# A change to a kernel

A Trainium2 kernel in raw Bass. Each change is traced through the code before it is run; then its result is given, and at the end why.

## The inputs

From the reference program:

~~~python
kernel_name = 'mk_prb_d1_jaxref_r8_5e9536'
~~~

The reference program's inputs, by name, type and shape:

~~~text
L0_attn_x: float32 [8, 512, 256]
L0_attn_W_cq: float32 [256, 128]
L0_attn_q_scale: float32 [128]
L0_attn_W_dq_nope: float32 [128, 2048]
L0_attn_W_dq_rope: float32 [128, 1024]
L0_attn_W_ckv: float32 [256, 64]
L0_attn_kv_scale: float32 [64]
L0_attn_W_dk_nope: float32 [64, 2048]
L0_attn_W_dv: float32 [64, 2048]
L0_attn_W_krope: float32 [256, 64]
L0_attn_W_o: float32 [2048, 256]
L0_ffn_gate_w: float32 [256, 32]
L0_ffn_wg: float32 [32, 256, 96]
L0_ffn_wu: float32 [32, 256, 96]
L0_ffn_wd: float32 [32, 96, 256]
L0_ffn_sg: float32 [256, 192]
L0_ffn_su: float32 [256, 192]
L0_ffn_sd: float32 [192, 256]
~~~

## The kernel

This version passes the check below. Parts that the changes do not touch are left out, as marked.

~~~python
from contextlib import ExitStack
import concourse.bass as bass
from concourse import mybir
F32 = mybir.dt.float32
F32R = mybir.dt.float32r
BF16 = mybir.dt.bfloat16
I32 = mybir.dt.int32
U8 = mybir.dt.uint8
ALU = mybir.AluOpType
ACT = mybir.ActivationFunctionType
AX = mybir.AxisListType
P = 128
B, S, H = 8, 512, 256
TT = S // P
KC = H // P
NH, NOPE, ROPE, VD = 16, 128, 64, 128
HALF = ROPE // 2
QR, KVR = 128, 64
NP_ = NH // 2
NE, FE, FSH, TOPK = 32, 96, 192, 6
HALFK = TOPK // 2
SC = -(-FSH // P)
NT = B * TT
HB = B // 2
GT = NT // 2
NTILE = NT * TOPK + NE
# ... lines 27 to 38 left out
Q_ORDER = [3, 2, 1, 0]
SWAP = [(i + 16) % 32 for i in range(32)]
def split(dve, act, hi, lo, src, hi_sem, hi_value, lo_sem, hi_inc=1):
    if act is not None:
        act.activation(hi, src, ACT.Copy).then_inc(hi_sem, hi_inc)
# ... lines 44 to 46 left out
def product3(pe, out, lhs, rhs, first, last, **kw):
    (lh, ll), (rh, rl) = lhs, rhs
    pe.matmul(out, lh, rh, start=first, stop=False, **kw)
    pe.matmul(out, lh, rl, start=False, stop=False, **kw)
    return pe.matmul(out, ll, rh, start=False, stop=last, **kw)
def build(nc, x, wc, wqr, nopeT, dkT, dvT, wo, qscale, kvscale, rope, route_row, tile_no, wgu, wd, sgu, sd, out):
    with ExitStack() as top:
        def sem(name):
            return top.enter_context(nc.semaphore(name))
# ... lines 56 to 68 left out
        def sb(name, shape, dt=F32):
            return top.enter_context(nc.sbuf_tensor(name, shape, dt))
# ... lines 71 to 74 left out
        ident = sb("ident", [P, P])
        owner = sb("owner", [2, P], U8)
        mask = sb("mask_add", [P, S])
        done = HeadsDone(sem)
        weights = ExpertWeights(nc, top, sem)
        owner_stored = sem("owner_stored")
        ps = top.enter_context(nc.psum_tensor("ps", [P, 8, 512], F32))
        with ExitStack() as ctx:
            attention(nc, ctx, sem, x, wc, wqr, nopeT, dkT, dvT, wo, qscale, kvscale, rope, route_row, tile_no, sgu, sd,
                      xn_dram, base_dram, nqt_dram, nkv_dram, kt_dram, wq_dram, wvo_dram, rope_dram, sorted_x, tile_expert,
                      comb, slot_of, slot_top, slot_no, ident, owner, owner_stored, mask, done, ps, weights, wgu, wd)
        with ExitStack() as ctx:
            last = LastHeads(nc, ctx, sem)
            experts(nc, sem, last, rope_dram, nqt_dram, kt_dram, nkv_dram, wq_dram, wvo_dram, done,
                    wgu, wd, sorted_x, sorted_y, ident, ps, weights)
            heads_last(nc, ctx, sem, last, mask, nqt_dram, nkv_dram, base_dram, sorted_y,
                       slot_no, ident, done, ps, out, weights)
def attention(nc, ctx, sem, x, wc, wqr, nopeT, dkT, dvT, wo, qscale, kvscale, rope, route_row, tile_no, sgu, sd,
              xn_dram, base_dram, nqt_dram, nkv_dram, kt_dram, wq_dram, wvo_dram, rope_dram, sorted_x, tile_expert,
# ... lines 94 to 99 stand in the diff
    rope_t = sb("rope_t", [P, 2, S])
    minus_half = sb("minus_half", [P, 2 * TT])
    nqt = [sb(f"f_nqt{i}", [P, 2, S], F32R) for i in range(2)]
    nkv = [sb(f"f_nkv{i}", [P, TT, KVR]) for i in range(2)]
    x_res = sb("f_x_res", [P, TT, H])
# ... lines 105 to 109 left out
    sd_sb = latents(nc.sbuf_tensor("sd_sb", [P, SC, H], F32))
    XBUF = 3
    x_in = [latents(nc.sbuf_tensor(f"x_in{i}", [P, TT, H], F32)) for i in range(XBUF)]
# ... lines 113 to 122 left out
    loaded = sem("weights_loaded")
# ... lines 124 to 131 left out
    with ExitStack() as pctx:
# ... lines 133 to 144 left out
        with nc.Block() as block:
            @block.sync
            def _(sp):
# ... lines 148 to 153 left out
                sp.dma_start(wc_sb[:], wc).then_inc(loaded, 16)
                sp.dma_start(rope_sb[:], rope).then_inc(table_loaded, 16)
                for chunk, at, first, n in ((0, 0, 0, P), (1, 0, FSH, P), (2, 0, P, FSH - P), (2, FSH - P, FSH + P, FSH - P)):
                    sp.dma_start(sgu_sb[:, :, chunk, at:at + n], sgu[:, :, first:first + n]).then_inc(loaded, 16)
                sp.dma_start(sd_sb[:, 0, :], sd[:, 0, :]).then_inc(loaded, 16)
                sp.dma_start(sd_sb[FSH - P:P, 1, :], sd[0:FSH - P, 1, :]).then_inc(loaded, 16)
                sp.dma_start(kvs_bc[:], kvscale.rearrange("(a r) -> a r", a=1).to_broadcast([P, KVR]))\
                  .then_inc(loaded, 16)
                sp.dma_start(route_c[:], route_row.to_broadcast([P, NSTEP + NE * NE])).then_inc(loaded, 16)
                sp.dma_start(tile_c[:], tile_no).then_inc(loaded, 16)
# ... lines 164 to 169 left out
                sp.wait_ge(loaded, 10 * 16)
                sp.wait_ge(table_loaded, 16)
            @block.gpsimd
            def _(pool):
                pool.memset(ident[:], 0.0).then_inc(consts_ready, 1)
                pool.memset(mask[:], 0.0).then_inc(consts_ready, 1)
# ... lines 176 to 213 left out
            def _(dve):
# ... lines 215 to 217 left out
                for h in range(2):
                    for a in range(2):
                        dve.tensor_scalar(by_quad[:, :, h, :, a, :], halves[:, :, h, a, :, :], qs[:, 0:1], SCALE,
                                          ALU.mult, ALU.mult).then_inc(prep_dve, 1)
                dve.wait_ge(absorbed, 1)
                dve.tensor_scalar(wq_f[:, :, 0, :].rearrange("p n (h r) -> p n h r", h=2),
                                  absorbed_ps.rearrange("p (n h) r -> p n h r", h=2), qs[:, 0:1], SCALE,
                                  ALU.mult, ALU.mult).then_inc(prep_dve, 1)
                dve.wait_ge(prep_dve, 5)
                split(dve, None, wq_s[0][:], wq_s[1][:], wq_f[:], prep_hi, 1, prep_lo)
                dve.wait_ge(absorbed, 2)
                split(dve, None, wvo_s[0][:], wvo_s[1][:], wvo_ps, prep_hi, 2, prep_lo)
# ... lines 230 to 233 left out
                    for h in range(2):
                        for a in range(2):
                            dve.tensor_copy(to[:, :, h, :, a, :], of[:, :, a, :, :]).then_inc(table_spread, 1)
    with lctx:
# ... lines 238 to 244 stand in the diff
            xn_dram, base_dram, nqt_dram, nkv_dram, kt_dram, tile_expert, zeros, zero_part, zeros_stored, EARLY,
            route_c, tile_c, earlier, every, slot_of, slot_top, slot_no, owner, owner_stored, f_nqt, f_nkv, x_res, done, weights):
    def sb(name, shape, dt=F32):
        return ctx.enter_context(nc.sbuf_tensor(name, shape, dt))
    room_a, room_b, room_c = weights.rooms()
# ... lines 250 to 254 left out
    xn = room_b.sb("xn", [P, TT, H])
    xnt = [room_a.sb(f"xnt{i}", [P, KC, S]) for i in range(2)]
    hidden = room_a.sb("sh_hidden", [P, SC, S])
    at = room_a.sb("sh_at", [P, SC, S])
# ... lines 259 to 269 left out
    nkv = room_c.sb("nkv_out", [P, TT, KVR])
    nqt = room_b.sb("nqt_out", [P, 2, S], F32R)
# ... lines 272 to 280 left out
    mask = sb("mask", [P, NT, NE], BF16)
# ... lines 282 to 324 left out
    with nc.Block() as block:
        @block.sync
        def _(sp):
# ... lines 328 to 335 left out
            def store_latents(i):
                sp.wait_ge(nq_lo, i + 1)
                sp.dma_start(nqt_dram[i], nqt[:].bitcast(F32)).then_inc(nq_stored, 16)
# ... lines 339 to 341 left out
            def body(i, j):
# ... lines 343 to 354 left out
                sp.dma_start(nkv_dram[i], nkv[:]).then_inc(nkv_stored, 16)
# ... lines 356 to 361 left out
            for i in range(2):
                sp.dma_start(f_nqt[i][:].bitcast(F32), nqt_dram[0]).then_inc(done.nqt_loaded[i], 16)
            for i in range(2):
                sp.dma_start(f_nkv[i][:], nkv_dram[0]).then_inc(done.nkv_loaded[i], 16)
            sp.dma_start(x_res[:], base_t[0]).then_inc(done.xres_loaded, 16)
# ... lines 367 to 524 left out
        def _(dve):
# ... lines 526 to 561 left out
            def latents(i):
# ... lines 563 to 574 left out
                for a in range(2):
                    part = slice(a * HALF, (a + 1) * HALF)
# ... lines 577 to 642 left out
            def routes():
                steps = [0]
                def chain(ins):
                    steps[0] += 1
                    ins.then_inc(route_chain, 1)
                    dve.wait_ge(route_chain, steps[0])
# ... lines 649 to 687 left out
    def sb(self, name, shape, dt=F32):
        size = 4
        for n in shape[1:]:
            size *= n
        assert self.at + size <= self.end, name
        tensor = self.nc.alloc_sbuf_tensor_at(name, shape, dt, offset=self.at)
        self.at += size
        return tensor
class ExpertWeights:
    CHUNKS = 8
    EACH = NE // CHUNKS
# ... lines 699 to 701 left out
    def __init__(self, nc, ctx, sem):
        size = KC * self.UP + self.DOWN
        ctx.enter_context(nc.sbuf_tensor("expert_region", [P, size // 4], F32))
# ... lines 705 to 723 left out
    def load_chunk(self, sp, n, wgu, wd):
        part = slice(n * self.EACH, (n + 1) * self.EACH)
        for kc in range(KC):
            sp.dma_start(self.wgu[kc][:, part, :], wgu[:, kc, part, :]).then_inc(self.chunk_loaded[n], 16)
        sp.dma_start(self.wd[:, part, :], wd[:, part, :]).then_inc(self.chunk_loaded[n], 16)
# ... lines 729 to 735 left out
class HeadsDone:
    def __init__(self, sem):
        self.nqt_loaded = [sem(f"nqt_loaded{i}") for i in range(2)]
        self.nkv_loaded = [sem(f"nkv_loaded{i}") for i in range(2)]
        self.xres_loaded = sem("xres_loaded")
        self.q_ready, self.q_abs, self.q_rope, self.q_done = sem("q_ready"), sem("q_abs"), sem("q_rope"), sem("q_done")
        self.q_turned, self.norms_turned, self.norms_copied = sem("q_turned"), sem("norms_turned"), sem("norms_copied")
        self.s_ready, self.max_ready, self.exp_done = sem("s_ready"), sem("max_ready"), sem("exp_done")
        self.rinv_ready, self.spread_ready = sem("rinv_ready"), sem("spread_ready")
# ... lines 745 to 751 stand in the diff
        return ctx.enter_context(nc.sbuf_tensor(name, shape, dt))
    room_a, room_b, room_c = weights.rooms()
# ... lines 754 to 760 stand in the diff
    carrier = sb("f_carrier", [P, ROWS])
    qa = room_c.sb("f_qa", [P, S])
    qb = sb("f_qb", [P, S])
    qt = [[room_b.sb(f"f_qt{i}{j}", [P, S]) for j in range(2)] for i in range(2)]
# ... lines 765 to 767 left out
    spread = sb("f_spread", [P, 2, TT, 2, KVR])
    one = sb("f_one", [P, 1])
    prob = room_a.sb("f_prob", [P, 2, TT, S])
    pt = room_b.sb("f_pt", [P, 2, PT_W])
    norms = room_c.sb("f_norms", [P, S])
    lat = room_c.sb("f_lat", [P, 2, S])
    lat_s = [room_c.sb("f_lat_hi", [P, NP_, S], F32R), sb("f_lat_lo", [P, NP_, S], F32R)]
    q_ps = [ps[:, 0, :], ps[:, 1, :]]
# ... lines 776 to 780 left out
    nqt_loaded, nkv_loaded, xres_loaded = done.nqt_loaded, done.nkv_loaded, done.xres_loaded
    q_ready, q_abs, q_rope, q_done = done.q_ready, done.q_abs, done.q_rope, done.q_done
    q_turned, norms_turned, norms_copied = done.q_turned, done.norms_turned, done.norms_copied
    s_ready, max_ready, exp_done = done.s_ready, done.max_ready, done.exp_done
# ... lines 785 to 827 left out
    with nc.Block() as block:
        @block.sync
        def _(sp):
# ... lines 831 to 833 left out
            def during(b):
                sp.wait_ge(q_ready, 2 * (NP_ * b + QUART))
                sp.dma_start(nqt[0][:].bitcast(F32), nqt_dram[b + 1]).then_inc(nqt_loaded[0], 16)
                sp.wait_ge(pv_ready, NP_ * b + QUART)
                sp.dma_start(nkv[0][:], nkv_dram[b + 1]).then_inc(nkv_loaded[0], 16)
                sp.wait_ge(q_ready, 2 * (NP_ * b + NP_))
                sp.dma_start(nqt[1][:].bitcast(F32), nqt_dram[b + 1]).then_inc(nqt_loaded[1], 16)
                sp.wait_ge(res_added, 4 * b + 2)
                sp.dma_start(x_res[:], base_t[b + 1]).then_inc(xres_loaded, 16)
                sp.wait_ge(pv_ready, NP_ * b + NP_)
                sp.dma_start(nkv[1][:], nkv_dram[b + 1]).then_inc(nkv_loaded[1], 16)
                sp.wait_ge(res_added, 4 * b + 4)
                sp.dma_start(base_dram[bass.ds(TT * b, TT)].rearrange("t p h -> p t h"), res[:]).then_inc(res_stored, 16)
# ... lines 847 to 850 left out
            for k in range(2):
                sp.dma_start(wq_dram[k], wq_s[k][:].bitcast(F32)).then_inc(kept, 16)
                sp.dma_start(wvo_dram[k], wvo_s[k][:].bitcast(F32)).then_inc(kept, 16)
            sp.dma_start(rope_dram, rope_t[:]).then_inc(kept, 16)
# ... lines 855 to 863 left out
            sp.dma_start(base_dram[TT * (HB - 1):TT * HB].rearrange("t p h -> p t h"), res[:]).then_inc(res_stored, 16)
        @block.gpsimd
        def _(pool):
# ... lines 867 to 883 left out
            def spread_inverses(b, p):
                pool.wait_ge(rinv_ready, NP_ * b + p + 1)
                pool.tensor_tensor(spread[:, p % 2], rinv[:, p % 2].rearrange("p i t -> p t i").unsqueeze(3)
                                   .to_broadcast([P, TT, 2, KVR]),
                                   one[:].unsqueeze(2).unsqueeze(3).to_broadcast([P, TT, 2, KVR]), ALU.mult)                    .then_inc(spread_ready, 1)
# ... lines 889 to 904 left out
        def _(pe):
            def queries(b, p, after_piece=None):
                if not (b == 0 and p == 0):
                    pe.wait_ge(q_abs, NH * b + 2 * p)
                    pe.wait_ge(q_rope, NP_ * b + p)
                if NP_ * b + p > 2:
                    pe.wait_ge(norms_copied, NP_ * b + p - 2)
                if p % QUART == 0:
                    pe.wait_ge(nqt_loaded[p // QUART], 16 * b + 16)
                for part in range(2):
                    if part == 1 and after_piece is not None:
                        pe.wait_ge(res_added, after_piece)
                    product3(pe, q_ps[part], [w[:, p, part, :] for w in wq_s],
                             [nqt[p // QUART][:, i, :] for i in range(2)], True, True).then_inc(q_ready, 1)
# ... lines 919 to 998 left out
        def _(act):
            def queries_latent(b, p):
                act.wait_ge(q_ready, 2 * (NP_ * b + p) + 1)
                for i in range(2):
                    act.activation(qt[p % 2][i][0:KVR, :], q_ps[0][i * KVR:(i + 1) * KVR, :], ACT.Copy).then_inc(q_abs, 1)
            def exps(b, g, k):
                qt = Q_ORDER[k]
# ... lines 1006 to 1010 left out
            def turned(b, g):
                act.wait_ge(pt_ready, NH * b + g + 1)
                act.activation(pt[:, g % 2, 512:PT_W], pt_ps[:, 512:PT_W], ACT.Copy).then_inc(pt_act, 1)
            def copy_norms(b, p):
                act.wait_ge(norms_turned, NP_ * b + p + 1)
                act.wait_ge(lat_normed, NP_ * b + p)
                act.activation(norms[:], norms_ps, ACT.Copy).then_inc(norms_copied, 1)
            def latent_hi(b, q):
                act.wait_ge(lat_normed, NP_ * b + q + 1)
                act.activation(lat_s[0][:, q, :], lat[:, q % 2, :], ACT.Copy).then_inc(lat_hi, 1)
            def step(bt, g):
                p, par = divmod(g, 2)
                nxt = bt.next_pair(p)
                if g < NH and par == 0:
# ... lines 1025 to 1027 left out
                    act.dma_start(xn_row[t % ROWS][:, 0:H], xn_dram[t]).then_inc(row_loaded[t % ROWS], 16)
# ... lines 1029 to 1049 left out
        def _(dve):
            def queries_rope(b, p):
                dve.wait_ge(q_ready, 2 * (NP_ * b + p) + 2)
                dve.stream_shuffle(qb[:], q_ps[1], SWAP)
                dve.tensor_tensor(qa[:], q_ps[1], rope_t[:, 0, :], ALU.mult).then_inc(q_rope, 1)
                dve.wait_ge(q_rope, NP_ * b + p + 1)
                dve.tensor_tensor(qb[:], qb[:], rope_t[:, 1, :], ALU.mult).then_inc(q_done, 1)
            def queries_sum(b, p, i):
                dve.wait_ge(q_done, NP_ * b + p + 1)
                rows = slice(i * ROPE, (i + 1) * ROPE)
                dve.tensor_tensor(qt[p % 2][i][KVR:P, :], qa[rows, :], qb[rows, :], ALU.add).then_inc(q_turned, 1)
            def maxima(b, g, k):
                qt = Q_ORDER[k]
# ... lines 1063 to 1067 left out
                dve.tensor_tensor_reduce(prob[:, i, qt, 0:w], s_ps[k % 2][:, 0:w], mask[:, S - w:S], -1.0, -MASKED,
                                         ALU.add, ALU.min, negmax[:, i, qt:qt + 1]).then_inc(max_ready, 1)
# ... lines 1070 to 1075 left out
            def latent_norm(b, p):
# ... lines 1077 to 1080 left out
                dve.tensor_tensor(lat[:, p % 2, :], o_ps, norms[:], ALU.mult).then_inc(lat_normed, 1)
            def residual(b, rnd, tp):
# ... lines 1083 to 1090 left out
                dve.tensor_tensor(tiles, acc_ps, base, ALU.add).then_inc(res_added, 1)
# ... lines 1092 to 1127 left out
            queries_rope(0, 0)
            queries_sum(0, 0, 0)
# ... lines 1130 to 1132 left out
def heads_last(nc, ctx, sem, last, mask, nqt_dram, nkv_dram, base_dram, sorted_y,
               slot_no, ident, done, ps, out, weights):
    def sb(name, shape, dt=F32):
        return ctx.enter_context(nc.sbuf_tensor(name, shape, dt))
    room = weights.whole()
    QUART = NP_ // 2
    NSUM = 4
    GROUP = NH // 2
    res = room.sb("l_res", [P, TT, H])
# ... lines 1142 to 1150 stand in the diff
    spread = sb("l_spread", [P, 2, TT, 2, KVR])
    prob = room.sb("l_prob", [P, 2, TT, S])
    pt = room.sb("l_pt", [P, 2, PT_W])
    norms = room.sb("l_norms", [P, S])
    lat = room.sb("l_lat", [P, 2, S])
    lat_s = [room.sb("l_lat_hi", [P, NP_, S], F32R), room.sb("l_lat_lo", [P, NP_, S], F32R)]
    q_ps = [ps[:, 0, :], ps[:, 1, :]]
    s_ps = [ps[:, 2, :], ps[:, 3, :]]
    norms_ps = ps[:, 0, :]
    pt_ps = ps[:, 4:7, :].rearrange("p b n -> p (b n)")
    o_ps = ps[:, 7, :]
    acc_ps = ps[:, 1, :].rearrange("p (t n) -> p t n", t=2)
    nqt_loaded, nkv_loaded = done.nqt_loaded, done.nkv_loaded
    q_ready, q_abs, q_rope, q_done = done.q_ready, done.q_abs, done.q_rope, done.q_done
    q_turned, norms_turned, norms_copied = done.q_turned, done.norms_turned, done.norms_copied
    s_ready, max_ready, exp_done = done.s_ready, done.max_ready, done.exp_done
# ... lines 1167 to 1171 left out
    base_loaded = [sem(f"sums_base{i}") for i in range(NSUM)]
    sums_stored = [sem(f"sums_stored{i}") for i in range(NSUM)]
# ... lines 1174 to 1177 left out
    class Batches:
# ... lines 1179 to 1188 left out
        def group(self, g):
            n, step = divmod(NH * (self.now - HB) + g, GROUP)
            return (n, step) if 0 <= n < len(GROUPS) else (None, step)
# ... lines 1192 to 1214 left out
    with nc.Block() as block:
        @block.sync
        def _(sp):
            def store_out(b):
                sp.wait_ge(res_added, 4 * b + 4)
                sp.dma_start(out_t[b], res[:]).then_inc(res_stored, 16)
            def during(b):
                sp.wait_ge(q_ready, 2 * (NP_ * b + QUART))
                sp.dma_start(nqt[0][:].bitcast(F32), nqt_dram[b + 1]).then_inc(nqt_loaded[0], 16)
                sp.wait_ge(pv_ready, NP_ * b + QUART)
                sp.dma_start(nkv[0][:], nkv_dram[b + 1]).then_inc(nkv_loaded[0], 16)
                sp.wait_ge(q_ready, 2 * (NP_ * b + NP_))
                sp.dma_start(nqt[1][:].bitcast(F32), nqt_dram[b + 1]).then_inc(nqt_loaded[1], 16)
                sp.wait_ge(pv_ready, NP_ * b + NP_)
                sp.dma_start(nkv[1][:], nkv_dram[b + 1]).then_inc(nkv_loaded[1], 16)
# ... lines 1230 to 1234 left out
            for buf in range(1, NSUM, 2):
                sp.wait_ge(sums_stored[buf], 16 * (len(GROUPS) // NSUM))
        @block.gpsimd
        def _(pool):
            def gather(n, m):
                k, t = divmod(m, TT)
                chain = gathered[n % 2][t]
                if k == 0 and t == 0:
                    pool.wait_ge(base_loaded[n % NSUM], 16 * (n // NSUM) + 16)
                if n >= 2 or k > 0:
                    pool.wait_ge(chain, 16 * (TOPK * (n // 2) + k))
                pool.indirect_dma_start(sums[n % NSUM][:, t, :], None, sorted_y,
                                        bass.IndirectOffsetOnAxis(ap=slot_no[:, TT * GROUPS[n] + t, k:k + 1], axis=0),
                                        compute_op=ALU.add).then_inc(chain, 16)
            def step(bt, g):
                n, at = bt.group(g)
# ... lines 1251 to 1256 stand in the diff
            def queries(b, p, after_piece=None):
                if not (b == 0 and p == 0):
                    pe.wait_ge(q_abs, NH * b + 2 * p)
                    pe.wait_ge(q_rope, NP_ * b + p)
                if NP_ * b + p > 2:
# ... lines 1262 to 1269 stand in the diff
                    product3(pe, q_ps[part], [w[:, p, part, :] for w in wq_s],
                             [nqt[p // QUART][:, i, :] for i in range(2)], True, True).then_inc(q_ready, 1)
            def scores(b, g, k):
                n = Q_ORDER[k]
                if k == 0:
                    pe.wait_ge(q_turned, NH * b + g + 1)
                    pe.wait_ge(q_abs, NH * b + g + 1)
# ... lines 1277 to 1279 left out
                mm = pe.matmul(s_ps[k % 2][:, 0:w], qt[g // 2 % 2][g % 2][:, n * P:w], kt[b - HB][:, 0:w], start=True, stop=True)
                mm.then_inc(s_ready, 1)
            def turn_norms(b, p):
                pe.wait_ge(q_abs, min(NH * b + 2 * p + 6, NH * B))
# ... lines 1284 to 1323 left out
            def step(bt, g):
                p, par = divmod(g, 2)
                todo = bt.piece(g)
                if todo:
                    def read():
                        pe.wait_ge(q_rope, NP_ * bt.now + p + 1)
# ... lines 1330 to 1332 left out
                if par == 0 and bt.next_pair(p):
                    queries(*bt.next_pair(p), 4 * todo[0] + 2 * todo[1] + todo[2] + 1 if todo else None)
# ... lines 1335 to 1338 left out
                    turn_norms(b, h // 2)
                    values(b, h // 2)
                if g < NH:
                    scores(bt.now, g, 2)
                if bt.back(g, 1):
# ... lines 1344 to 1350 stand in the diff
        @block.scalar
        def _(act):
            def load_base(n):
                if n >= NSUM and n % 2 == 1:
                    act.wait_ge(sums_stored[n % NSUM], 16 * (n // NSUM))
                if n >= NSUM and n % 2 == 0:
                    act.wait_ge(res_added, 4 * GROUPS[n - NSUM] + 2)
                act.dma_start(sums[n % NSUM][:], base_t[GROUPS[n]]).then_inc(base_loaded[n % NSUM], 16)
            def store_sums(n):
                for t in range(TT):
                    act.wait_ge(gathered[1][t], 16 * TOPK * (n // 2 + 1))
                act.dma_start(out_t[GROUPS[n]], sums[n % NSUM][:]).then_inc(sums_stored[n % NSUM], 16)
            def queries_latent(b, p):
                act.wait_ge(q_ready, 2 * (NP_ * b + p) + 1)
                for i in range(2):
                    act.activation(qt[p % 2][i][0:KVR, :], q_ps[0][i * KVR:(i + 1) * KVR, :], ACT.Copy).then_inc(q_abs, 1)
            def exps(b, g, k):
                qt = Q_ORDER[k]
# ... lines 1369 to 1371 left out
                act.activation(prob[:, i, qt, 0:w], prob[:, i, qt, 0:w], ACT.Exp, bias=negmax[:, i, qt:qt + 1],
                               scale=-1.0, accum_out=rowsum[:, g // 2 % 2, i, qt:qt + 1]).then_inc(exp_done, 1)
            def turned(b, g):
                act.wait_ge(pt_ready, turns(b) + g + 1)
                first = 512 * (g % 2)
                act.activation(pt[:, g % 2, first:PT_W], pt_ps[:, first:PT_W], ACT.Copy).then_inc(pt_act, 1)
            def spread_inverses(b, p):
                act.wait_ge(rinv_ready, NP_ * b + p + 1)
                act.activation(spread[:, p % 2], rinv[:, p % 2].rearrange("p i t -> p t i").unsqueeze(3)
                               .to_broadcast([P, TT, 2, KVR]), ACT.Copy).then_inc(spread_ready, 1)
            def copy_norms(b, p):
                act.wait_ge(norms_turned, NP_ * b + p + 1)
                act.wait_ge(lat_normed, NP_ * b + p)
                act.activation(norms[:], norms_ps, ACT.Copy).then_inc(norms_copied, 1)
            def latent_hi(b, q):
                act.wait_ge(lat_normed, NP_ * b + q + 1)
                act.activation(lat_s[0][:, q, :], lat[:, q % 2, :], ACT.Copy).then_inc(lat_hi, 1)
            def step(bt, g):
                p, par = divmod(g, 2)
                nxt = bt.next_pair(p)
                n, at = bt.group(g)
                if at == 2 and n is not None and n + 1 < len(GROUPS):
                    load_base(n + 1)
                n, at = bt.group(g - GROUP)
                if at == 3 and n is not None and n % 2 == 1:
                    store_sums(n)
                if g < NH:
                    exps(bt.now, g, 0)
                if nxt and par == 0:
# ... lines 1401 to 1406 stand in the diff
                if par == 1 and bt.back(g, 3):
                    b, h = bt.back(g, 3)
                    copy_norms(b, h // 2)
                if par == 1 and bt.back(g, 5):
                    b, h = bt.back(g, 5)
                    latent_hi(b, h // 2)
                if g < NH:
                    exps(bt.now, g, 2)
                if bt.back(g, 1):
# ... lines 1416 to 1423 stand in the diff
            def queries_rope(b, p):
                dve.wait_ge(q_ready, 2 * (NP_ * b + p) + 2)
                dve.stream_shuffle(qb[:], q_ps[1], SWAP)
                dve.tensor_tensor(qa[:], q_ps[1], rope_t[:, 0, :], ALU.mult).then_inc(q_rope, 1)
                dve.wait_ge(q_rope, NP_ * b + p + 1)
                dve.tensor_tensor(qb[:], qb[:], rope_t[:, 1, :], ALU.mult).then_inc(q_done, 1)
            def queries_sum(b, p, i):
                dve.wait_ge(q_done, NP_ * b + p + 1)
                rows = slice(i * ROPE, (i + 1) * ROPE)
                dve.tensor_tensor(qt[p % 2][i][KVR:P, :], qa[rows, :], qb[rows, :], ALU.add).then_inc(q_turned, 1)
            def maxima(b, g, k):
                qt = Q_ORDER[k]
# ... lines 1436 to 1440 left out
                dve.tensor_tensor_reduce(prob[:, i, qt, 0:w], s_ps[k % 2][:, 0:w], mask[:, S - w:S], -1.0, -MASKED,
                                         ALU.add, ALU.min, negmax[:, i, qt:qt + 1]).then_inc(max_ready, 1)
# ... lines 1443 to 1448 left out
            def latent_norm(b, p):
# ... lines 1450 to 1453 left out
                dve.tensor_tensor(lat[:, p % 2, :], o_ps, norms[:], ALU.mult).then_inc(lat_normed, 1)
# ... lines 1455 to 1458 left out
            def residual(b, rnd, tp):
# ... lines 1460 to 1469 left out
                dve.tensor_tensor(tiles, acc_ps, base, ALU.add).then_inc(res_added, 1)
# ... lines 1471 to 1480 left out
            def step(bt, g):
# ... lines 1482 to 1493 left out
                if nxt and par == 1:
                    queries_rope(*nxt)
                if now:
                    maxima(bt.now, g, 2)
                if nxt and par == 1:
                    queries_sum(*nxt, 0)
                if par == 1 and bt.back(g, 5):
                    b, h = bt.back(g, 5)
                    latent_lo(b, h // 2)
                if now:
# ... lines 1504 to 1512 stand in the diff
class LastHeads:
    def __init__(self, nc, ctx, sem):
        def sb(name, shape, dt=F32):
            return ctx.enter_context(nc.sbuf_tensor(name, shape, dt))
        self.wq = [sb("l_wq_hi_h", [P, NP_, 2, P], F32R), sb("l_wq_lo_h", [P, NP_, 2, P], F32R)]
        self.wvo = [sb("l_wvo_hi_h", [P, NP_, H], F32R), sb("l_wvo_lo_h", [P, NP_, H], F32R)]
        self.rope = sb("l_rope_t", [P, 2, S])
# ... lines 1520 to 1525 stand in the diff
        if n < 2:
            sp.dma_start(self.wq[n][:].bitcast(F32), wq_dram[n]).then_inc(self.loaded, 16)
        elif n < 4:
            sp.dma_start(self.wvo[n - 2][:].bitcast(F32), wvo_dram[n - 2]).then_inc(self.loaded, 16)
        elif n == 4:
            sp.dma_start(self.rope[:], rope_dram).then_inc(self.loaded, 16)
        elif n < 5 + B - HB:
            b = n - 5
            sp.dma_start(self.kt[b][:], kt_dram[b]).then_inc(self.loaded, 16)
        elif n < 7 + B - HB:
            i = n - 5 - (B - HB)
            sp.dma_start(self.nqt[i][:].bitcast(F32), nqt_dram[HB]).then_inc(done.nqt_loaded[i], 16)
            sp.dma_start(self.nkv[i][:], nkv_dram[HB]).then_inc(done.nkv_loaded[i], 16)
def experts(nc, sem, last, rope_dram, nqt_dram, kt_dram, nkv_dram, wq_dram, wvo_dram, done,
            wgu, wd, sorted_x, sorted_y, ident, ps, weights):
    with ExitStack() as ctx:
        sorted_tiles(nc, ctx, sem, last, rope_dram, nqt_dram, kt_dram, nkv_dram, wq_dram, wvo_dram, done,
                     wgu, wd, sorted_x, sorted_y, ident, ps, weights)
def sorted_tiles(nc, ctx, sem, last, rope_dram, nqt_dram, kt_dram, nkv_dram, wq_dram, wvo_dram, done,
                 wgu, wd, sorted_x, sorted_y, ident, ps, weights):
    def sb(name, shape, dt=F32):
        return ctx.enter_context(nc.sbuf_tensor(name, shape, dt))
    ITER = 32
    PAIRS = ITER // 2
    NIT = NTILE // ITER
    AHEAD, EACH = weights.AHEAD, weights.EACH
    rows_in, wgu_sb, wd_sb, expert_row = weights.rows_in, weights.wgu, weights.wd, weights.expert_row
    in_loaded, chunk_loaded, expert_loaded = weights.in_loaded, weights.chunk_loaded, weights.expert_loaded
    OUT = 4
    rows_out = [sb(f"rows_out{i}", [P, 2, H]) for i in range(OUT)]
    xt = [sb(f"xt_e{i}", [P, KC, P]) for i in range(2)]
    hidden = [sb(f"hidden{i}", [P, FE]) for i in range(2)]
    act_f = [sb(f"act_f{i}", [P, FE]) for i in range(2)]
    at = [sb(f"at{i}", [FE, P]) for i in range(2)]
# ... lines 1560 to 1569 stand in the diff
    y_ready, y_copied = sem("y_ready"), sem("y_copied")
    in_pairs = sorted_x.rearrange("(r s p) h -> r p s h", s=2, p=P)
    out_pairs = sorted_y.rearrange("(r s p) h -> r p s h", s=2, p=P)
    def iterations(eng, body):
        for i in range(NIT):
            body(i)
    def tile(i, j, lag):
        c = ITER * i + j - lag
        return None if isinstance(c, int) and not 0 <= c < NTILE else c
    with nc.Block() as block:
        @block.sync
        def _(sp):
# ... lines 1582 to 1585 left out
            def store(r):
                sp.wait_ge(y_copied, 2 * r + 2)
                sp.dma_start(out_pairs[r], rows_out[r % OUT][:]).then_inc(out_stored[r % OUT], 16)
            def body(i):
                for d in range(PAIRS):
                    if i == 0 and d % 2 == 0 and weights.EARLY + d // 2 < weights.CHUNKS:
                        weights.load_chunk(sp, weights.EARLY + d // 2, wgu, wd)
                    if i == 1 and d == 0:
                        sp.wait_ge(done.res_stored, 16 * HB + 16)
                    if i == 1:
                        last.load(sp, d, rope_dram, nqt_dram, kt_dram, nkv_dram, wq_dram, wvo_dram, done)
                    r = PAIRS * i + d
                    if r >= 2:
                        store(r - 2)
                    if AHEAD <= r + AHEAD - 1 < NTILE // 2:
                        load(r + AHEAD - 1, (d + AHEAD - 1) % AHEAD)
# ... lines 1602 to 1609 stand in the diff
            def steps(i, js):
                read = {}
                def read_experts(j):
                    first = ITER // 4 * i + j // 4
                    read[j // 4] = pe.value_load(words[0:1, bass.ds(first, 1)], min_val=0, max_val=ALL_LAST)
                def expert_of(j):
                    if j // 4 not in read:
                        read_experts(j)
                    return (read[j // 4] >> 8 * (j % 4)) & (NE - 1)
                for j in js:
                    par = j % 2
                    c = tile(i, j, 0)
                    if c is not None:
                        if par == 0:
                            pe.wait_ge(in_loaded[j // 2 % AHEAD], 16 * (PAIRS // AHEAD * i + j // (2 * AHEAD)) + 16)
                        for kc in range(KC):
                            mm = pe.transpose(xt_ps[par][:, kc * P:(kc + 1) * P],
                                              rows_in[j // 2 % AHEAD][:, par, kc * P:(kc + 1) * P], ident[:])
                        mm.then_inc(xt_ready, 1)
                    c = tile(i, j, 1)
                    if c is not None:
                        owner = expert_of(j - 1)
                        pe.wait_ge(xt_copied, c + 1)
                        if c % EACH == 0 and c // EACH < weights.CHUNKS:
                            pe.wait_ge(chunk_loaded[c // EACH], 16 * (KC + 1))
                        for kc in range(KC):
                            mm = pe.matmul(gu_ps[1 - par], xt[1 - par][:, kc, :],
                                           wgu_sb[kc][:, bass.ds(owner, 1), :].rearrange("p a f -> p (a f)"),
                                           start=kc == 0, stop=kc == KC - 1)
                        mm.then_inc(gu_ready, 1)
                    if j % 4 == 0 and tile(i, j, 0) is not None:
                        read_experts(j)
                    c = tile(i, j, 2)
                    if c is not None:
                        pe.wait_ge(act_done, c + 1)
                        pe.transpose(at_ps[par], act_f[par][:], ident[:]).then_inc(at_ready, 1)
                    c = tile(i, j, 3)
                    if c is not None:
                        owner = expert_of(j - 3)
                        pe.wait_ge(at_copied, c + 1)
                        if not (isinstance(c, int) and c < 2):
                            pe.wait_ge(y_copied, c - 1)
# ... lines 1652 to 1659 stand in the diff
                for j in js:
                    par = j % 2
                    c = tile(i, j, 0)
                    if c is not None:
                        act.wait_ge(xt_ready, c + 1)
                        act.activation(xt[par][:].rearrange("p k t -> p (k t)"), xt_ps[par], ACT.Copy)\
                           .then_inc(xt_copied, 1)
                    c = tile(i, j, 1)
                    if c is not None:
                        act.wait_ge(gu_ready, c + 1)
                        act.activation(hidden[1 - par][:], gu_ps[1 - par][:, 0:FE], ACT.Silu).then_inc(silu_done, 1)
                    c = tile(i, j, 3)
                    if c is not None:
                        r = c // 2
                        act.wait_ge(y_ready, c + 1)
                        if c % 2 == 0 and r >= OUT:
                            act.wait_ge(out_stored[r % OUT], 16 * (r // OUT))
                        act.activation(rows_out[r % OUT][:, c % 2, :], y_ps[1 - par], ACT.Copy)\
# ... lines 1678 to 1683 stand in the diff
            def steps(i, js):
                read = {}
                def read_experts(j):
                    first = ITER // 4 * i + j // 4
                    read[j // 4] = dve.value_load(words[0:1, bass.ds(first, 1)], min_val=0, max_val=ALL_LAST)
                def expert_of(j):
                    if j // 4 not in read:
                        read_experts(j)
                    return (read[j // 4] >> 8 * (j % 4)) & (NE - 1)
                for j in js:
                    par = j % 2
                    c = tile(i, j, 1)
                    if c is not None:
                        share = rows_in[(j - 1) // 2 % AHEAD][:, 1 - par, bass.ds(H + expert_of(j - 1), 1)]
                        dve.wait_ge(silu_done, c + 1)
                        dve.scalar_tensor_tensor(act_f[1 - par][:], hidden[1 - par][:], share,
                                                 gu_ps[1 - par][:, FE:2 * FE], ALU.mult, ALU.mult).then_inc(act_done, 1)
                    c = tile(i, j, 2)
                    if c is not None:
                        dve.wait_ge(at_ready, c + 1)
# ... lines 1704 to 1709 stand in the diff
    from concourse.bass_utils import run_bass_kernel_spmd
    def arr(name):
        return np.asarray(inputs["L0_" + name])
    def rows(a, n=P):
        return a.reshape(-1, n, a.shape[-1]).transpose(1, 0, 2)
    halves = np.concatenate([np.arange(0, ROPE, 2), np.arange(1, ROPE, 2)])
    wqr = arr("attn_W_dq_rope").reshape(QR, NH, ROPE)[:, :, halves]
# ... lines 1717 to 1720 left out
    inv_freq = (np.float32(1.0) / np.float32(10000.0) ** (np.arange(HALF, dtype=np.float32) * np.float32(2.0 / ROPE)))
    ang = np.arange(S, dtype=np.float32)[:, None] * inv_freq.astype(np.float32)[None, :]
# ... lines 1723 to 1753 left out
~~~

## The check

Each version is built for the chip and then run in the instruction-level simulator with its race detector on. The run must end, and the outputs must be finite and agree with the reference within bounds. A version can fail by a data race, a semaphore race, a deadlock, NaN or inf, wrong values, a read of memory that it has not written, or a refusal by the build. The simulator fills memory that was never written with NaN and refuses most reads of bytes that still belong to an earlier tile.

## Change 1, to the kernel above

~~~diff
--- before.py
+++ after.py
@@ -94,6 +94,7 @@
               comb, slot_of, slot_top, slot_no, ident, owner, owner_stored, mask, done, ps, weights, wgu, wd):
     def sb(name, shape, dt=F32):
         return ctx.enter_context(nc.sbuf_tensor(name, shape, dt))
+    res = sb("f_res", [P, TT, H])
     wq_s = [sb("wq_hi", [P, NP_, 2, P], F32R), sb("wq_lo", [P, NP_, 2, P], F32R)]
     wvo_s = [sb("wvo_hi", [P, NP_, H], F32R), sb("wvo_lo", [P, NP_, H], F32R)]
     kt_s = sb("kt_s", [P, HB, S])
@@ -238,7 +239,7 @@
         project(nc, lctx, sem, x_t, x_in, x_loaded, XBUF, wc_sb, sgu_sb, sd_sb, kvs_bc, kt_s, rope_sb, minus_half, ident, comb, ps,
                 xn_dram, base_dram, nqt_dram, nkv_dram, kt_dram, tile_expert, zeros, zero_part, zeros_stored, EARLY,
                 route_c, tile_c, earlier, every, slot_of, slot_top, slot_no, owner, owner_stored, nqt, nkv, x_res, done, weights)
-    heads_first(nc, ctx, sem, nqt, nkv, x_res, wq_s, wvo_s, kt_s, rope_t, ident, mask, ps,
+    heads_first(nc, ctx, sem, nqt, nkv, x_res, res, wq_s, wvo_s, kt_s, rope_t, ident, mask, ps,
                 nqt_dram, nkv_dram, wq_dram, wvo_dram, rope_dram, base_dram, xn_dram, sorted_x, comb, slot_no, zeros, zero_part, zeros_stored, EARLY, done,
                 weights, wgu, wd, tile_expert, owner_stored)
 def project(nc, ctx, sem, x_t, x_in, x_loaded, XBUF, wc_sb, sgu_sb, sd_sb, kvs_bc, kt_s, rope_sb, minus_half, ident, comb, ps,
@@ -745,7 +746,7 @@
         self.pt_dve, self.pv_ready, self.lat_normed = sem("pt_dve"), sem("pv_ready"), sem("lat_normed")
         self.lat_hi, self.lat_lo = sem("lat_hi"), sem("lat_lo")
         self.acc_ready, self.res_added, self.res_stored = sem("acc_ready"), sem("res_added"), sem("res_stored")
-def heads_first(nc, ctx, sem, nqt, nkv, x_res, wq_s, wvo_s, kt_s, rope_t, ident, mask, ps,
+def heads_first(nc, ctx, sem, nqt, nkv, x_res, res, wq_s, wvo_s, kt_s, rope_t, ident, mask, ps,
                 nqt_dram, nkv_dram, wq_dram, wvo_dram, rope_dram, base_dram, xn_dram, sorted_x, comb, slot_no, zeros, zero_part, zeros_stored, EARLY, done,
                 weights, wgu, wd, tile_expert, owner_stored):
     def sb(name, shape, dt=F32):
@@ -754,7 +755,6 @@
     QUART = NP_ // 2
     TILES = NT // HB
     ROWS = 4
-    res = sb("f_res", [P, TT, H])
     primer = sb("f_primer", [P, 1])
     carry = sb("f_carry", [P, 2 * TT])
     xn_row = [sb(f"f_xn_row{i}", [P, HW]) for i in range(ROWS)]
@@ -1142,9 +1142,8 @@
     carry = sb("l_carry", [P, 2 * TT])
     wq_s, wvo_s, rope_t, kt, nqt, nkv = last.wq, last.wvo, last.rope, last.kt, last.nqt, last.nkv
     sums = [sb(f"l_sums{i}", [P, TT, H]) for i in range(NSUM)]
-    qa = room.sb("l_qa", [P, S])
-    qb = sb("l_qb", [P, S])
-    qt = [[room.sb(f"l_qt{i}{j}", [P, S]) for j in range(2)] for i in range(2)]
+    qa, qb = last.qa, last.qb
+    qt = [last.qt, [room.sb(f"l_qt1{j}", [P, S]) for j in range(2)]]
     negmax = sb("l_negmax", [P, 2, TT])
     rowsum = sb("l_rowsum", [P, 2, 2, TT])
     rinv = sb("l_rinv", [P, 2, 2, TT])
@@ -1251,6 +1250,8 @@
                 if n is not None:
                     for m in range(HALFK * at, HALFK * (at + 1)):
                         gather(n, m)
+            for o, stored in enumerate(weights.out_stored):
+                pool.wait_ge(stored, 16 * (NTILE // 2 // len(weights.out_stored)))
             pipeline(step)(pool)
         @block.tensor
         def _(pe):
@@ -1262,8 +1263,6 @@
                     pe.wait_ge(norms_copied, NP_ * b + p - 2)
                 if p % QUART == 0:
                     pe.wait_ge(nqt_loaded[p // QUART], 16 * b + 16)
-                if b == HB and p == 0:
-                    pe.wait_ge(last.loaded, 16 * last.LOADS)
                 for part in range(2):
                     if part == 1 and after_piece is not None:
                         pe.wait_ge(res_added, after_piece)
@@ -1344,7 +1343,6 @@
                     turn(*bt.back(g, 1))
                 if g < NH:
                     scores(bt.now, g, 3)
-            queries(HB, 0)
             pipeline(step)(pe)
             for tp in range(2):
                 piece(B - 1, 1, tp, lambda: pe.wait_ge(res_added, 4 * (B - 1) + 2 + tp))
@@ -1401,6 +1399,10 @@
                     queries_latent(*nxt)
                 if g < NH:
                     exps(bt.now, g, 1)
+                if bt.group(g) == (0, 0):
+                    for o, stored in enumerate(weights.out_stored):
+                        act.wait_ge(stored, 16 * (NTILE // 2 // len(weights.out_stored)))
+                    load_base(0)
                 if par == 0 and bt.back(g, 2):
                     b, h = bt.back(g, 2)
                     spread_inverses(b, h // 2)
@@ -1416,8 +1418,6 @@
                     turned(*bt.back(g, 1))
                 if g < NH:
                     exps(bt.now, g, 3)
-            load_base(0)
-            queries_latent(HB, 0)
             pipeline(step)(act)
         @block.vector
         def _(dve):
@@ -1504,9 +1504,6 @@
                     maxima(bt.now, g, 3)
                 if par == 0 and bt.back(g, 1):
                     turned(*bt.back(g, 1))
-            dve.wait_ge(last.loaded, 16 * last.LOADS)
-            queries_rope(HB, 0)
-            queries_sum(HB, 0, 0)
             pipeline(step)(dve)
             for tp in range(2):
                 residual(B - 1, 1, tp)
@@ -1520,6 +1517,9 @@
         self.kt = [sb(f"l_kt{i}", [P, S]) for i in range(B - HB)]
         self.nqt = [sb(f"l_nqt{i}", [P, 2, S], F32R) for i in range(2)]
         self.nkv = [sb(f"l_nkv{i}", [P, TT, KVR]) for i in range(2)]
+        self.qa = sb("l_qa", [P, S])
+        self.qb = sb("l_qb", [P, S])
+        self.qt = [sb(f"l_qt0{j}", [P, S]) for j in range(2)]
         self.loaded = sem("l_weights_loaded")
         self.LOADS = 2 + 2 + 1 + (B - HB)
     def load(self, sp, n, rope_dram, nqt_dram, kt_dram, nkv_dram, wq_dram, wvo_dram, done):
@@ -1560,10 +1560,11 @@
     ALL_LAST = sum((NE - 1) << 8 * k for k in range(4))
     words = expert_row[:].bitcast(I32)
     xt_ps = [ps[:, i, 0:H] for i in range(2)]
+    q_ps = [ps[:, 0, :], ps[:, 1, :]]
     gu_ps = [ps[:, 2 + i, 0:2 * FE] for i in range(2)]
     at_ps = [ps[0:FE, 4 + i, 0:P] for i in range(2)]
     y_ps = [ps[:, 6 + i, 0:H] for i in range(2)]
-    out_stored = [sem(f"rows_stored{i}") for i in range(OUT)]
+    out_stored = weights.out_stored = [sem(f"rows_stored{i}") for i in range(OUT)]
     xt_ready, xt_copied = sem("ext_ready"), sem("ext_copied")
     gu_ready, silu_done, act_done = sem("gu_ready"), sem("silu_done"), sem("act_done")
     at_ready, at_copied = sem("at_ready"), sem("at_copied")
@@ -1602,8 +1603,6 @@
             iterations(sp, body)
             for r in range(NTILE // 2 - 2, NTILE // 2):
                 store(r)
-            for o in range(OUT):
-                sp.wait_ge(out_stored[o], 16 * (NTILE // 2 // OUT))
         @block.tensor
         def _(pe):
             pe.wait_ge(expert_loaded, 16)
@@ -1652,8 +1651,16 @@
                         pe.matmul(y_ps[1 - par], at[1 - par][:],
                                   wd_sb[:, bass.ds(owner, 1), :].rearrange("p a h -> p (a h)"), start=True, stop=True)\
                           .then_inc(y_ready, 1)
+            def first_queries():
+                pe.wait_ge(last.loaded, 16 * last.LOADS)
+                pe.wait_ge(done.nqt_loaded[0], 16 * HB + 16)
+                for part in range(2):
+                    product3(pe, q_ps[part], [w[:, 0, part, :] for w in last.wq],
+                             [last.nqt[0][:, i, :] for i in range(2)], True, True).then_inc(done.q_ready, 1)
             iterations(pe, lambda i: steps(i, range(ITER)))
-            steps(NIT, range(3))
+            steps(NIT, range(1))
+            first_queries()
+            steps(NIT, range(1, 3))
         @block.scalar
         def _(act):
             def steps(i, js):
@@ -1678,6 +1685,9 @@
                            .then_inc(y_copied, 1)
             iterations(act, lambda i: steps(i, range(ITER)))
             steps(NIT, range(3))
+            act.wait_ge(done.q_ready, 2 * NP_ * HB + 1)
+            for i in range(2):
+                act.activation(last.qt[i][0:KVR, :], q_ps[0][i * KVR:(i + 1) * KVR, :], ACT.Copy).then_inc(done.q_abs, 1)
         @block.vector
         def _(dve):
             dve.wait_ge(expert_loaded, 16)
@@ -1704,6 +1714,15 @@
                         dve.tensor_copy(at[par][:], at_ps[par]).then_inc(at_copied, 1)
             iterations(dve, lambda i: steps(i, range(ITER)))
             steps(NIT, range(3))
+            dve.wait_ge(last.loaded, 16 * last.LOADS)
+            dve.wait_ge(done.q_ready, 2 * NP_ * HB + 2)
+            dve.stream_shuffle(last.qb[:], q_ps[1], SWAP)
+            dve.tensor_tensor(last.qa[:], q_ps[1], last.rope[:, 0, :], ALU.mult).then_inc(done.q_rope, 1)
+            dve.wait_ge(done.q_rope, NP_ * HB + 1)
+            dve.tensor_tensor(last.qb[:], last.qb[:], last.rope[:, 1, :], ALU.mult).then_inc(done.q_done, 1)
+            dve.wait_ge(done.q_done, NP_ * HB + 1)
+            dve.tensor_tensor(last.qt[0][KVR:P, :], last.qa[0:ROPE, :], last.qb[0:ROPE, :], ALU.add)\
+               .then_inc(done.q_turned, 1)
 def kernel(**inputs):
     import numpy as np
     import concourse.bacc as bacc
~~~

### Trace

1. The hunks in order.
- `attention`: `res = sb("f_res", ...)` is now allocated first in that context and passed to `heads_first`, where the old allocation is removed. Size is TT*H*4 = 4096 bytes per partition.
- `heads_last`: `qa`, `qb` and `qt[0]` come from `last`; `qt[1]` stays in `room`.
- `heads_last` gpsimd: waits on four `out_stored` semaphores before `pipeline(step)`.
- `heads_last` PE: the `last.loaded` wait and `queries(HB, 0)` are removed.
- `heads_last` ACT: `load_base(0)` moves into `step` behind `out_stored` waits; `queries_latent(HB, 0)` is removed.
- `heads_last` DVE: the `last.loaded` wait, `queries_rope` and `queries_sum(HB, 0, 0)` are removed.
- `LastHeads`: adds qa, qb and two qt tensors, 2048 bytes each, 8192 in all.
- `sorted_tiles`: adds `q_ps` on banks 0 and 1, publishes `weights.out_stored`, removes SP's final waits, and adds `first_queries` on PE plus tails on ACT and DVE.

2. Constants. TT=4, NT=32, NP_=8, NH=16, HB=4, NTILE=32*6+32=224, ITER=32, NIT=7, OUT=4, PAIRS=16. There are 112 pairs, 28 per output buffer, so the final value is 16*28=448. The new waits use `NTILE // 2 // len(weights.out_stored)` = 28, the same value.

3. PE tail. `steps(NIT, range(1))` has j=0: tile(7,0,0)=224 is None; lag 1 gives c=223, gate/up into `gu_ps[1]`; lag 2 gives c=222, a transpose into bank 4; lag 3 gives c=221, into `y_ps[1]`, bank 7. Then `first_queries` writes banks 0 and 1. Do earlier readers of those banks remain? `xt_ps[0]` and `xt_ps[1]` are read by ACT's copies into `xt`, with `xt_copied`. PE waits `xt_copied >= c+1 = 224` at lag 1 of j=0, which covers both tiles 222 and 223. That closes the bank handover from ACT to PE.

4. Remaining PE steps. `steps(NIT, range(1, 3))`: j=1: lag 1 gives 224, None; lag 2 gives 223; lag 3 gives 222, needing `expert_of(-2+...)`. In detail, `expert_of(j - 3)` at j=1 is `expert_of(-2)`, key -2//4=-1, `first` = 8*7-1 = 55, and the shift is 8*(-2 % 4)=16, the byte for tile 222. `read` is fresh in the second call, so `read_experts(-2)` reloads with the correct j//4=-1. At j=2, `expert_of(-1)` gives key -1, already present, shift 24, tile 223. At j=0, `expert_of(-1)` and `expert_of(-3)` both use word 55. Splitting `read` across the two calls costs one value_load only.

5. Do the first queries have their operands? `last.load` is called with d=0..15 at i==1. LOADS = 2+2+1+4 = 9, and n=0..8 increment `loaded`: 144. n=9 and 10 load nqt and nkv. PE waits `16 * last.LOADS` = 144, the total of all its increments. For `nqt_loaded[0]`: `attention` adds 16 once, `during(b)` in `heads_first` adds for b+1; if batches 0..3 are served there, the total is 16*4=64 and `last.load` makes it 80 = 16*HB+16. `queries(HB,0)` waited 16*b+16=80, identical. SP issues these at i=1, well before, and none depends on the query, so no cycle arises there.

6. Semaphore values. `q_ready` after four batches: 2*8*4=64. The new matmuls raise it to 65 and 66. ACT waits 2*8*4+1=65; DVE waits 66. `queries_latent(4,0)` used 65 and `queries_rope(4,0)` used 66. `q_rope` becomes 33 and DVE waits 8*4+1=33; `q_done` likewise 33. `q_turned` gains one increment as `queries_sum(HB,0,0)` did. `q_abs` gains 2, reaching 66. The second half, `queries_sum(HB, 0, 1)`, was not in the removed prologue, so the pipeline step already does it; its qt[0][1] rows and qa/qb are `last` tensors in both places, so the data carries over.

7. Removed PE waits inside `queries(HB,0)`. The block had: `q_abs >= NH*4`, `q_rope >= 32`, `norms_copied >= NP_*b+p-2 = 30`. Is something now lost? `q_abs` 64 and `q_rope` 32 were reached inside `heads_first`, whose `nc.Block()` ended before the sorted tiles began. Bank 0 also held the norms; banks 0 and 1 were used since by `xt_ps`, ordered by step 3. Do raw Block ends order engines? The former code relied on block ends for banks 2 to 7 as well, for example `s_ps` after `gu_ps`, with no cross-block waits printed, and `expert_region` views are reused across blocks.

8. Bank conflict inside the sorted block. ACT reads `q_ps[0]`, bank 0, after `q_ready` 65, while PE writes bank 1 for part 1: different banks. DVE reads bank 1 after 66, once its three matmuls complete in order. PE's later work is on banks 4+par: at j=1 the transpose goes to `at_ps[1]`, and `y_ps[0]`, `y_ps[1]`. None meets 0 or 1. ACT and DVE use separate banks.

9. Deadlock check. PE in `first_queries` waits only for DMAs. ACT's `steps(NIT, range(3))` needs PE's y for tiles 222 and 223, issued after `first_queries`; PE does not wait for ACT's tail there. DVE needs `at_ready` for 223, likewise. SP at i==1,d==0 waits `done.res_stored >= 16*HB+16` = 80. Is that still attainable? Its hunk is not changed: `res_stored` increments come from `heads_first`. That is untouched context.

10. Same-engine read-after-write on DVE. `stream_shuffle` writes qb without an increment; the multiply by `rope[:,1]` reads qb after waiting for the `q_rope` of the following instruction. That matches `queries_rope`. The final add waits for `q_done` 33. qa and qb reads are covered. Quadrants: `last.qa[0:ROPE]` and `last.qb[0:ROPE]` both start at 0; output starts at KVR=64. ACT writes rows 0..63 of `qt[1]` from PSUM rows 64..127, as before.

11. First scores in `heads_last`. `scores(HB,0,0)` waits `q_turned >= 65` and `q_abs >= 65`, both met. Then `queries(HB,1)` at par 0 waits `q_abs >= 66` and `q_rope >= 33`, guarding banks 0 and 1.

12. SP's final waits on `out_stored` are gone. Who now needs them? First, the gathers read `sorted_y`: gpsimd waits for all four at 448 before `pipeline(step)`, so that closes. Second, SBUF: `rows_out` (4 × 2*256*4 = 8192 bytes) and other tensors of `experts`' inner ExitStack are freed at its end, and `heads_last` allocates into those addresses with `sb`. SP's stores may still be reading `rows_out` then. Which tensors land there?

13. `heads_last` sb tensors begin after `last`'s. Printed order: `carry` (32 bytes), four `l_sums` (4096 each), then `negmax`, `rowsum`, `rinv`, ..., `spread` of 2*4*2*64*4 = 4096 bytes. `sorted_tiles` begins at the same address with `rows_out0..3`, 4096 bytes each, 16384 in all (2*256*4=2048 per buffer gives 8192). Corrected: [P,2,256] fp32 is 2048 bytes per buffer, so `rows_out` spans 8192. The small carry and possibly left-out tensors (1142 area) come first, then `l_sums0` at about 32..4128, `l_sums1` to 8224. So `rows_out` lies under `carry`, sums 0 and sums 1. Negmax and later lie beyond 16 KiB, outside. Before, `l_qb` followed there too.

14. `l_sums0` is first written by `load_base(0)`, which waits for all `out_stored`. `l_sums1` by `load_base(1)` at group step 2, later on the same ACT queue. What about `l_carry`? Its 32 bytes sit on `rows_out0`. The writer of `carry` is in left-out lines; in these programs it likely belongs to DVE's `residual` or `maxima` scratch. `rows_out0` is last stored for r=108, and r=111 is the last. `rows_out0`'s store is issued after `y_copied` 218, three pairs before the end, but DVE has no completion wait on it. Shape [P, 2*TT] with `minus_half` [P, 2*TT] beside it suggests the reciprocal or stream work per pair.

15. Does another order cover carry? The ends of a block order engine streams, yet a DMA completes asynchronously; no printed wait of DVE names `rows_stored0`. ACT's own chain gives `y_copied`, not the store. However `act.wait_ge(out_stored[r % OUT], 16 * (r // OUT))` for the last use of buffer 0 (r=108) is 16*27=432, covering only the previous store. If `carry` is written by DVE before any engine that saw 448 signals it, that is unordered. ACT takes all four waits at the step where `bt.group(g) == (0, 0)`, which is now=HB, g=0, since divmod(0,8) = (0,0). That sits after `exps(HB,0,1)` and before `exps(HB,0,2)`. DVE work depending on ACT's `exps(…,2)` or later is thus ordered after all stores. A carry used with the row sums (reciprocals, needing all exps of a pair) comes after; the name and width 2*TT match `rinv` of one pair [2,TT]. Maxima write `prob` and `negmax`, not carry.

16. Room tensors: `prob`, `pt` in `weights.whole()` overlie the expert weights, whose PE reads ended with the block. `in_loaded` DMAs are all awaited by PE. `res` in room is written late.

17. `load_base(0)` is earlier than `bt.group(g)` at==2's `load_base(1)`: (0,0) at g=0 precedes g=2. Gather n=0 waits `base_loaded[0] >= 16`, which ACT supplies; gpsimd's step 0 merely waits, and ACT does not need gpsimd before `load_base(0)`. Could (0,0) match twice? `now`=HB, g=0 only. The pipeline covers each g once for each batch.

18. `res` move. `f_res` allocated earlier in the same ctx means it is no longer in space freed by the projection. Peak during `project` rises by 4096 bytes; the peak in `sorted_tiles` rises by 8192, and in `heads_last` by 6144. The total cannot be formed from the printed lines. The move matters for overlap: `LastHeads` starts at the base of ctx, where `f_res` now sits. The last `base_dram` store from `res` is awaited through `res_stored` at i==1,d==0 before `last.load`, so `l_wq_hi_h` over `f_res` is safe. With that move, `rows_out` and `xt`, which lie past the larger `last`, no longer meet `f_res`. The new `last.qa`, `qb`, `qt` are written only at the tail.

19. Weighing. Values, waits and banks agree on all printed lines. The riskiest access is `l_sums0` or `l_carry` over `rows_out` while a store is in flight; `load_base(0)`'s `out_stored` waits close the first, and the same ACT waits appear to order the second. Unseen: space, and the writer of `carry`. The forecast is a pass.

Verdict before the run: it passes the check (chance of passing: 77 in 100).

### Result

The version failed with a data race.

~~~text
RaceCondition: Single-core race (core 0)
WRITE(l_carry) without proper synchronization with prior op READ(rows_out0) that updates rows_stored0 to 448, but this WRITE only waited on rows_stored0 >= 432. The prior op is SDMA packets on HWDGE queue of SP (qSPDynamicHW) engines 0,1,2,3,4,5,6,7,8,9,10,11,12,13,14,15 (#363 on engine 0).
Prior Instruction I-8593 :  SP DMACopy wait:S[y_copied]>=218 out=[dt.float32@sorted_y_set+7077888:[[256, 128], [32768, 2], [1, 256]]] in=[dt.float32@rows_out0_set:[[512, 128], [256, 2], [1, 256]]] queue=qSPDynamicHW mode=Copy oob_is_err=True cce_op=AluOpType.bypass single_packet=False ant_dge_precooked=True  update:S[rows_stored0]+=16
Current Instruction I-25349 : DVE Memset wait:S[s_ready]>=257 out=[dt.float32@l_carry_set:[[8, 128], [1, 1]]] mode=Const constant=0 
~~~

## Trying a fix

Step 14 found this: the DVE Memset, waiting only `s_ready` >= 257, writes `l_carry` over `rows_out0` before store 448 is known. Step 15's order through ACT comes too late. Allocating `carry` after `sums` removes the overlap without delaying DVE; only guarded sums then cover the 8192 bytes.

~~~diff
--- before.py
+++ after.py
@@ -1140,7 +1140,7 @@
     GROUP = NH // 2
     res = room.sb("l_res", [P, TT, H])
-    carry = sb("l_carry", [P, 2 * TT])
     wq_s, wvo_s, rope_t, kt, nqt, nkv = last.wq, last.wvo, last.rope, last.kt, last.nqt, last.nkv
     sums = [sb(f"l_sums{i}", [P, TT, H]) for i in range(NSUM)]
+    carry = sb("l_carry", [P, 2 * TT])
     qa, qb = last.qa, last.qb
     qt = [last.qt, [room.sb(f"l_qt1{j}", [P, S]) for j in range(2)]]
~~~

`l_sums0` and `l_sums1` now cover exactly the four `rows_out` buffers, and ACT waits for every store before loading either. `carry` starts 16384 bytes in, beyond the 12800 bytes of `sorted_tiles`. The space total and the addresses from `negmax` onward stay unchanged. The remaining risk is another early access that this first race hid; the printed accesses show none, so a pass is likely. Chance of passing: 88 in 100.

The patched version passed the check.

The run confirms that the race is gone and that no later failure was hidden behind it; the patched version was not run on a chip. Step 14 had found only the overlap of `carry` with `rows_out0` and DVE's missing completion wait; the memset and its wait for `s_ready` >= 257 come from the message. The patch cures the fault by layout. It adds no wait, keeps the whole change, DVE's early start included, and gives up no overlap. It holds only while `sums` spans `rows_out`: an `sb` tensor placed before `sums` and first written with no order after the stores would bring the hazard back. No other printed place needs mending.

## Why change 1 failed

Before the change, SP ended its program in `sorted_tiles` with

`for o in range(OUT): sp.wait_ge(out_stored[o], 16 * (NTILE // 2 // OUT))`

so nothing in `heads_last` could start before every store of `rows_out` had landed. The change leaves that order to gpsimd and ACT alone.

The rule is on the Trainium skill's page "DMA: Bandwidth & Descriptors": only the full completion count shows that a DMA has finished. The end of a block does not supply that count for these SP stores. A chip has no order here either; a late read would put the memset's zero into `sorted_y`. How often that would happen is not known, since it was not run on a chip.

The trace in hindsight. Steps 13 and 14 found the place, `carry` on `rows_out0`, and step 15 began with 432 as the only covered value, against the 448 of step 2. Step 15 then closed it by guesswork: "Maxima write `prob` and `negmax`, not carry", and the width 2*TT was taken to mean work on row sums. No printed line of the kernel shows which instruction writes `carry` first.

The printed code gave DVE no `out_stored` wait at all. ACT's waits sit after `exps(bt.now, g, 1)`, so they order nothing in DVE's first maxima of batch HB. With the SP waits gone, any early DVE write to `carry` was open, and that should have set the forecast. Step 19's "appear to order the second" repeats the guess.

Several counts hold on recount: 28 stores per buffer, 144 for `last.loaded`, `q_ready` 65 and 66, `rows_out` 8192 bytes. Step 13's 4096 per `rows_out` buffer was corrected there to 2048.

To carry over. When a DMA completion wait is moved past the end of a block, list every tensor that later takes the buffer's bytes, however small, and require that each first writer is ordered after the store, as by a wait for the store's full count, its own or one on another engine whose later signal it waits for. An overlap whose writer is not shown stays open until such an order or another layout closes it; a name or shape does not.
